# A change to a kernel

A Trainium2 kernel in Tile for eight cores. Each change is traced through the code before it is run; then its result is given, and at the end why.

## The inputs

From the reference program:

~~~python
kernel_name = 'mk_cond_resid_d2_seqx_r2_f672d7'
_drawn_inputs = setup_float32
def setup_float32(seed: int=0):
    np.random.seed(seed)
    _w = jnp.asarray
    def _rec_inputs():
        import jax
        import jax.numpy as jnp
        _rk = jax.random.key(0)
        x = -0.000125 + 0.9999 * jax.random.normal(jax.random.fold_in(_rk, 1), (16, 512, 512), jnp.float32)
        _lenS = 512 - jax.random.randint(jax.random.fold_in(_rk, 7), (16,), 0, max(1, 512 // 4) + 1, jnp.int32)
        _lenS2 = 512 - jax.random.randint(jax.random.fold_in(_rk, 8), (16,), 0, max(1, 512 // 4) + 1, jnp.int32)
        cond_1024 = -0.00493535 + 1.00056 * jax.random.normal(jax.random.fold_in(_rk, 11), (16, 512), jnp.float32)
        return (x, cond_1024)
    x, cond_1024 = _rec_inputs()
    def _L0_cond_setup():
        import jax, jax.numpy as jnp
        import numpy as np
        import math
        N, T, D, H = (64, 256, 512, 512)
        key = jax.random.key(0)
        k1, k2, k3, k4 = jax.random.split(key, 4)
        x = jax.random.normal(k1, (N, T, D), dtype=jnp.float32)
        h0 = jax.random.normal(k2, (N, H), dtype=jnp.float32)
        Wx = jax.random.normal(k3, (D, 4 * H), dtype=jnp.float32) / math.sqrt(D)
        Wh = jax.random.normal(k4, (H, 4 * H), dtype=jnp.float32) / math.sqrt(H)
        b = jnp.zeros((4 * H,), dtype=jnp.float32)
        return {'x': x, 'h0': h0, 'Wx': Wx, 'Wh': Wh, 'b': b}
    _L0_cond_all = _L0_cond_setup()
    _L0_cond_in = {k: v for k, v in _L0_cond_all.items() if k in ('Wx', 'Wh', 'b')}
    del _L0_cond_all
    def _L1_cond_setup():
        import jax, jax.numpy as jnp
        import numpy as np
        N, T, D, H = (128, 256, 512, 512)
        key = jax.random.key(0)
        k1, k2, k3, k4 = jax.random.split(key, 4)
        x = jax.random.normal(k1, (N, T, D), dtype=jnp.float32)
        h0 = jax.random.normal(k2, (N, H), dtype=jnp.float32)
        Wx = jax.random.normal(k3, (D, H), dtype=jnp.float32) / np.sqrt(D)
        Wh = jax.random.normal(k4, (H, H), dtype=jnp.float32) / np.sqrt(H)
        b = jnp.zeros((H,), dtype=jnp.float32)
        return {'x': x, 'h0': h0, 'Wx': Wx, 'Wh': Wh, 'b': b}
    _L1_cond_all = _L1_cond_setup()
    _L1_cond_in = {k: v for k, v in _L1_cond_all.items() if k in ('Wx', 'Wh', 'b')}
    del _L1_cond_all
    return {'x': x, 'cond_1024': cond_1024, 'L0_cond_Wx': _L0_cond_in['Wx'], 'L0_cond_Wh': _L0_cond_in['Wh'], 'L0_cond_b': _L0_cond_in['b'], 'L1_cond_Wx': _L1_cond_in['Wx'], 'L1_cond_Wh': _L1_cond_in['Wh'], 'L1_cond_b': _L1_cond_in['b']}
def setup_float32(seed=0):
    import zlib
    import numpy as np
    out = dict(_drawn_inputs(seed))
    spreads = {'L0_cond_b': (0.0, 0.1), 'L1_cond_b': (0.0, 0.1)}
    factors = {}
    for name, (base, spread) in spreads.items():
        noise = np.random.default_rng([zlib.crc32(name.encode()), seed]).standard_normal(out[name].shape)
        drawn = base * np.exp(spread * noise) if base else spread * noise
        out[name] = jnp.asarray(drawn.astype(out[name].dtype))
    for name, factor in factors.items():
        out[name] = (out[name] * factor).astype(out[name].dtype)
    return out
def setup_inputs():
    return {k: jnp.asarray(v).astype(jnp.bfloat16) for k, v in setup_float32(0).items()}
~~~

## The kernel

This version passes the check below. Lines that stand in the diff are not repeated here, as marked.

~~~python
# ... lines 1 to 41 stand in the diff
        "cond_1024": (("core_b", "hbm"), None),
    }
class Streams:
    def __init__(self, tc, tag, engines):
        self.engines = engines
# ... lines 47 to 179 stand in the diff
            bank = B[m]
            free = {"g": ("Ag", j, t - 1), "f": ("Ao", j, t - 1), "o": ("Af", j, t)}[ty]
# ... lines 182 to 188 stand in the diff
            for n, g in enumerate(gates):
                c = COL[g] + j * 128
                d = ((t - lo) * 2 + SLOT[g] % 2) * NB
                fin_mm = last and n == len(gates) - 1
                end = fin_mm and t == hi - 1 and ty != "f"
                l0.add("pe", ("P" + ty, j, t), [("H", k, t - 1), free], lambda d=d, c=c, end=end: pe.matmul(
                    bank[:, d:d + NB], Wh0[:, k, c:c + 128], hid(t - 1, k), start=False, stop=end, skip_group_check=True), signal=fin_mm)
        def l0_ew(kind, j, t):
            p, q = t % 2, (t + 1) % 2
            gi = GI[j][p][:]
            by3 = gi.rearrange("p (d b three) -> p d b three", d=2, three=3)
            C3 = Ct[j][p][:].rearrange("p (b three) -> p b three", three=3)[:, :, 2]
            Cp = Ct[j][q][:].rearrange("p (b three) -> p b three", three=3)[:, :, 2]
            F, O, TT = FO[j][p][:, 0:NB], FO[j][p][:, NB:2 * NB], Tt[j][p]
# ... lines 203 to 211 stand in the diff
                l0.add("act", (kind, j, t), [("Po", j, t)], lambda: act.activation(O, B[4 + j][:, df + NB:df + 2 * NB], AF.Sigmoid))
            elif kind == "T":
                l0.add("act", (kind, j, t), [("S", j, t)], lambda: act.activation(TT[:], C3, AF.Tanh, scale=0.5))
            elif kind == "M":
                l0.add("dve", (kind, j, t), [("Af", j, t), ("S", j, t - 1)], lambda: dve.tensor_tensor(by3[:, 1, :, 2], F, Cp, ALU.mult))
            elif kind == "S":
                l0.add("dve", (kind, j, t), [("M", j, t), ("Ag", j, t)], lambda: dve.tensor_tensor_scan(
# ... lines 219 to 317 stand in the diff
~~~

## The check

Each version is built for the chip and then run in the instruction-level simulator with its race detector on. The run must end, and the outputs must be finite and agree with the reference within bounds. A version can fail by a data race, a semaphore race, a deadlock, NaN or inf, wrong values, a read of memory that it has not written, or a refusal by the build. The simulator fills memory that was never written with NaN and refuses most reads of bytes that still belong to an earlier tile. Tile gives a tile its slot at its first write; tiles of one tag take their slots in the order in which the code first writes them, while other ready work may be reordered; a deadlock over slots is found when the kernel is built.

## Change 1, to the kernel above

~~~diff
--- before.py
+++ after.py
@@ -1,41 +1,47 @@
 import concourse.bass as bass
 import concourse.tile as tile
 from concourse import mybir
-from concourse.kernels.custom_comms.mesh import tile_mesh_allgather_device
+from concourse.kernels.custom_comms.operand import get_peer_info
+from concourse.libnrt import ArmIdentity
+from concourse.masks import make_identity
 AF = mybir.ActivationFunctionType
 ALU = mybir.AluOpType
 BF = mybir.dt.bfloat16
 F32 = mybir.dt.float32
-GROUPS = [list(range(8))]
 NB = 4
 T = 512
-TB = 64
-NBLK = T // TB
-LAG = 2
+XB = 32
+NXB = T // XB
+GROUPS = [32] * 14 + [16] * 3 + [8, 4, 4]
+START = [sum(GROUPS[:i]) for i in range(len(GROUPS))]
+NG = len(GROUPS)
+NSB = 4
+XCHUNKS = [(1, 4), (4, 8), (8, 12), (12, 16)]
 ORDER = [
-    ("g", 2, 0, 0), ("g", 2, 3, 0), ("f", 2, 0, 0), ("g", 2, 2, 0), ("f", 2, 2, 0), ("f", 2, 3, 0), ("f", 0, 2, 0),
-    ("f", 0, 1, 0), ("f", 0, 0, 0), ("g", 0, 2, 0), ("g", 0, 0, 0), ("f", 3, 2, 0), ("g", 3, 0, 0), ("g", 3, 2, 0),
-    ("f", 0, 3, 0), ("f", 1, 2, 0), ("f", 1, 0, 0), ("f", 3, 0, 0), ("g", 1, 2, 0), ("g", 1, 0, 0), ("f", 3, 1, 0),
-    ("f", 1, 3, 0), ("g", 1, 3, 0), ("f", 3, 3, 0), ("g", 3, 3, 0), ("f", 1, 1, 0), ("f", 2, 1, 0), ("g", 0, 3, 0),
-    ("o", 1, 2, 0), ("o", 0, 2, 0), ("o", 3, 2, 0), ("o", 2, 2, 0), ("o", 1, 0, 0), ("g", 3, 1, 0), ("g", 1, 1, 0),
-    ("g", 0, 1, 0), ("g", 2, 1, 0), ("o", 2, 0, 0), ("o", 0, 0, 0), ("o", 3, 0, 0), ("o", 3, 1, 0), ("o", 0, 3, 0),
-    ("o", 2, 3, 0), ("o", 3, 3, 0), ("o", 2, 1, 0), ("o", 1, 1, 0), ("o", 1, 3, 0), ("o", 0, 1, 0),
+    ("g", 1, 1, 0), ("f", 1, 0, 0), ("g", 1, 0, 0), ("g", 1, 3, 0), ("f", 1, 1, 0), ("f", 1, 3, 0), ("f", 0, 0, 0),
+    ("g", 0, 0, 0), ("f", 0, 1, 0), ("g", 0, 1, 0), ("f", 0, 2, 0), ("f", 3, 1, 0), ("g", 3, 1, 0), ("g", 3, 0, 0),
+    ("f", 3, 3, 0), ("f", 3, 0, 0), ("f", 2, 1, 0), ("f", 1, 2, 0), ("f", 2, 0, 0), ("g", 2, 1, 0), ("f", 3, 2, 0),
+    ("g", 2, 0, 0), ("g", 3, 3, 0), ("f", 0, 3, 0), ("g", 2, 3, 0), ("f", 2, 3, 0), ("f", 2, 2, 0), ("g", 0, 3, 0),
+    ("o", 0, 1, 0), ("o", 1, 1, 0), ("o", 2, 1, 0), ("o", 3, 1, 0), ("o", 0, 0, 0), ("g", 1, 2, 0), ("g", 3, 2, 0),
+    ("g", 0, 2, 0), ("g", 2, 2, 0), ("o", 2, 0, 0), ("o", 1, 0, 0), ("o", 3, 0, 0), ("o", 1, 2, 0), ("o", 3, 2, 0),
+    ("o", 1, 3, 0), ("o", 3, 3, 0), ("o", 0, 3, 0), ("o", 2, 3, 0), ("o", 0, 2, 0), ("o", 2, 2, 0),
 ]
 SELF_LAST = [
-    1, 0, 1, 1,
+    1, 1, 0, 1,
 ]
 ACT_ORDER = [
-    ("Ao", 1, -1), ("T", 1, -1), ("Af", 2, 0), ("Af", 0, 0), ("Ag", 2, 0), ("Ag", 0, 0), ("Af", 3, 0),
-    ("Af", 1, 0), ("Ag", 3, 0), ("Ao", 2, 0), ("T", 2, 0), ("T", 0, 0), ("Ag", 1, 0), ("Ao", 0, 0),
+    ("Ao", 2, -1), ("T", 2, -1), ("Af", 1, 0), ("Af", 0, 0), ("Ag", 1, 0), ("Ag", 0, 0), ("Af", 3, 0),
+    ("Af", 2, 0), ("Ag", 3, 0), ("Ao", 1, 0), ("T", 1, 0), ("T", 0, 0), ("Ag", 2, 0), ("Ao", 0, 0),
     ("T", 3, 0), ("Ao", 3, 0),
 ]
 DVE_ORDER = [
-    ("H", 3, -1), ("H", 1, -1), ("M", 2, 0), ("M", 0, 0), ("S", 2, 0), ("S", 0, 0), ("M", 3, 0),
-    ("M", 1, 0), ("S", 3, 0), ("H", 2, 0), ("S", 1, 0), ("H", 0, 0),
+    ("H", 3, -1), ("H", 2, -1), ("M", 1, 0), ("M", 0, 0), ("S", 1, 0), ("S", 0, 0), ("M", 3, 0),
+    ("M", 2, 0), ("S", 3, 0), ("H", 1, 0), ("S", 2, 0), ("H", 0, 0),
 ]
 SLOT = {"g": 0, "i": 1, "f": 2, "o": 3}
 RG = 16
 COL = {"i": 0, "f": 512, "o": 1024, "g": 1536}
+ARMS = 128
 def input_shard_spec():
     return {
         "x": (("core_b", "hbm"), None, None),
@@ -47,133 +53,144 @@
         self.sem = {e: tc.alloc_semaphore(f"{tag}_{e}") for e in engines}
         self.count = {e: 0 for e in engines}
         self.pos = {}
-        self.seen = {e: {o: 0 for o in engines} for e in engines}
         self.ops = {e: [] for e in engines}
     def add(self, e, key, waits, fn, signal=True, own_last=False):
         if signal:
             self.count[e] += 1
-            self.pos[key] = (e, self.count[e])
+            self.pos[key] = (self.sem[e], self.count[e])
         self.ops[e].append((waits, fn, signal, own_last))
     def emit(self, e):
         eng = self.engines[e]
+        seen = {}
         for waits, fn, signal, own_last in self.ops[e]:
             need = {}
             for key in waits:
-                if key in self.pos:
-                    o, n = self.pos[key]
-                    if n > self.seen[e][o]:
-                        need[o] = max(need.get(o, 0), n)
-            for o, n in need.items():
-                self.seen[e][o] = n
-            items = sorted(need.items(), key=lambda it: (it[0] != e) != own_last)
-            for o, n in items[:-1]:
-                eng.wait_ge(self.sem[o], n)
+                sem, n = key[1:] if key[0] == "ext" else self.pos.get(key, (None, 0))
+                if n > seen.get(id(sem), 0):
+                    need[id(sem)] = (sem, max(n, need.get(id(sem), (sem, 0))[1]))
+            items = sorted(need.values(), key=lambda it: (it[0] is not self.sem[e]) != own_last)
+            for sem, n in items:
+                seen[id(sem)] = n
+            for sem, n in items[:-1]:
+                eng.wait_ge(sem, n)
             ins = fn()
             if items:
-                o, n = items[-1]
-                ins.wait_op(self.sem[o], n, "sem-ge")
+                ins.wait_op(items[-1][0], items[-1][1], "sem-ge")
             if signal:
                 ins.then_inc(self.sem[e], 1)
-        self.ops[e] = []
 def kernel(tc, ins, outs):
     nc = tc.nc
-    pe, act, dve = nc.tensor, nc.scalar, nc.vector
+    pe, act, dve, pool, sp = nc.tensor, nc.scalar, nc.vector, nc.gpsimd, nc.sync
     out = outs[0]
     pid = nc.partition_id()
-    with tc.sbuf_pool(name="sb", bufs=1) as sb, tc.psum_pool(name="ps", bufs=1) as ps:
+    with tc.sbuf_pool(name="sb", bufs=1) as sb, tc.psum_pool(name="ps", bufs=1) as ps, \
+            tc.tile_pool(name="dram", bufs=1, space=bass.MemoryType.DRAM) as dr:
         Wh0 = sb.tile([128, 4, 2048], BF, name="Wh0")
+        Wx0 = sb.tile([128, 4, 2048], BF, name="Wx0")
         Wh1 = sb.tile([128, 4, 512], BF, name="Wh1")
         Wx1 = sb.tile([128, 4, 512], BF, name="Wx1")
         ident = sb.tile([128, 128], BF, name="ident")
         ones = sb.tile([128, 128], BF, name="ones")
         b1m = sb.tile([128, 512], BF, name="b1m")
+        b0r = sb.tile([16, 128], BF, name="b0r")
+        b0f = sb.tile([128, 16], F32, name="b0f")
+        c0r = sb.tile([NB, 512], BF, name="c0r")
         c0T = sb.tile([128, 4, NB], BF, name="c0T")
-        xT = sb.tile([128, 4, NB, T], BF, name="xT")
+        xs0 = sb.tile([128, 512], BF, name="xs0")
+        xs = sb.tile([128, NXB, 512], BF, name="xs")
+        xT0 = sb.tile([128, 4, NB, XB], BF, name="xT0")
+        xT = sb.tile([128, NXB, 4, NB, XB], BF, name="xT")
         xW = sb.tile([128, T, 4, 16], BF, name="xW")
-        mine = [sb.tile([128, TB * 16], BF, name=f"mine{i}") for i in range(3)]
-        recv = [sb.tile([128, 8, TB * 16], BF, name=f"recv{i}") for i in range(2)]
-        hin = [sb.tile([128, TB * 16], BF, name=f"hin{i}") for i in range(3)]
-        x1 = sb.tile([128, TB, 16], BF, name="x1")
-        h1 = [sb.tile([128, TB, 16], BF, name=f"h1_{i}") for i in range(2)]
-        y = sb.tile([128, 4, NB, TB], BF, name="y")
+        Ht = sb.tile([128, T * 16], BF, name="Ht")
+        x1 = [sb.tile([128, 32, 16], BF, name=f"x1_{i}") for i in range(2)]
+        h1 = [sb.tile([128, 32, 16], BF, name=f"h1_{i}") for i in range(2)]
+        y = [sb.tile([128, 4, NB, 32], BF, name=f"y_{i}") for i in range(2)]
+        yt = [sb.tile([4 * n, 512], BF, name=f"yt{g}") for g, n in enumerate(GROUPS)]
+        gath = [dr.tile([3, 4 * n, 512], BF, name=f"gath{g}") if g < NG - NSB else sb.tile([4 * n, 3, 512], BF, name=f"gath{g}")
+                for g, n in enumerate(GROUPS)]
         GI = [[sb.tile([128, 24], F32, name=f"GI{j}{p}") for p in range(2)] for j in range(4)]
         FO = [[sb.tile([128, 2 * NB], F32, name=f"FO{j}{p}") for p in range(2)] for j in range(4)]
         Ct = [[sb.tile([128, 12], F32, name=f"C{j}{p}") for p in range(2)] for j in range(4)]
         Tt = [[sb.tile([128, NB], F32, name=f"T{j}{p}") for p in range(2)] for j in range(4)]
+        zero = sb.tile([128, 512], BF, name="zero")
         B = [ps.tile([128, 512], F32, name=f"B{i}") for i in range(8)]
-        from concourse.masks import make_identity
+        for b in range(NB):
+            act.dma_start(out=xs0[b * XB:(b + 1) * XB, :], in_=ins["x"][b, 0:XB, :])
+        Wx_v = ins["L0_cond_Wx"][:, :].rearrange("(k p) c -> p k c", p=128)
+        Wh_v = ins["L0_cond_Wh"][:, :].rearrange("(k p) c -> p k c", p=128)
+        for q in range(4):
+            sp.dma_start(out=Wx0[:, q, :], in_=Wx_v[:, q, :])
+        act.dma_start(out=b0r[:], in_=ins["L0_cond_b"][:].rearrange("(m p) -> m p", p=128))
+        act.dma_start(out=c0r[:], in_=ins["cond_1024"][:, :])
+        for q in range(4):
+            sp.dma_start(out=Wh0[:, q, :], in_=Wh_v[:, q, :])
         make_identity(nc, ident[:])
-        nc.gpsimd.memset(ones[:], 1.0)
-        nc.gpsimd.memset(b1m[:], 0.0)
-        for m in mine:
-            nc.gpsimd.memset(m[:], 0.0)
         for j in range(4):
             for p in range(2):
-                nc.gpsimd.memset(Ct[j][p][:], 0.0)
-                nc.gpsimd.memset(GI[j][p][:], 0.0)
-                nc.gpsimd.memset(GI[j][p][:].rearrange("p (d b three) -> p d b three", d=2, three=3)[:, 0, :, 1], 1.0)
-                nc.gpsimd.memset(GI[j][p][:].rearrange("p (d b three) -> p d b three", d=2, three=3)[:, 1, :, 0], 1.0)
-        with tc.sbuf_pool(name="setup", bufs=1) as su:
-            xs = su.tile([128, 4, NB, 512], BF, name="xs")
-            Wx0 = su.tile([128, 4, 2048], BF, name="Wx0")
-            b0 = su.tile([128, 16], BF, name="b0")
-            b0f = su.tile([128, 16], F32, name="b0f")
-            for q in range(4):
-                eng = nc.sync if q % 2 == 0 else nc.scalar
-                eng.dma_start(out=xs[:, q, :, :], in_=ins["x"][:, q * 128:(q + 1) * 128, :].rearrange("b p d -> p b d"))
-            nc.sync.dma_start(out=Wx0[:], in_=ins["L0_cond_Wx"][:, :].rearrange("(k p) c -> p k c", p=128))
-            nc.scalar.dma_start(out=Wh0[:], in_=ins["L0_cond_Wh"][:, :].rearrange("(k p) c -> p k c", p=128))
-            nc.sync.dma_start(out=Wh1[:], in_=ins["L1_cond_Wh"][:, :].rearrange("(k p) c -> p k c", p=128))
-            nc.scalar.dma_start(out=Wx1[:], in_=ins["L1_cond_Wx"][:, :].rearrange("(k p) c -> p k c", p=128))
-            nc.sync.dma_start(out=b1m[0:1, :], in_=ins["L1_cond_b"][:].unsqueeze(0))
-            with nc.allow_non_contiguous_dma("small transposed loads"):
-                nc.sync.dma_start(out=b0[:], in_=ins["L0_cond_b"][:].rearrange("(m p) -> p m", p=128))
-                for b in range(NB):
-                    nc.scalar.dma_start(out=c0T[:, :, b], in_=ins["cond_1024"][b, :].rearrange("(k p) -> p k", p=128))
-            dve.tensor_copy(b0f[:], b0[:])
-            dve.tensor_scalar_mul(b0f[:, 0:4], b0f[:, 0:4], 0.5)
-            nc.gpsimd.tensor_scalar_mul(Wx0[:, :, 0:512], Wx0[:, :, 0:512], 0.5)
-            nc.gpsimd.tensor_scalar_mul(Wh0[:, :, 0:512], Wh0[:, :, 0:512], 0.5)
-            nbank = 0
-            for q in range(4):
-                for b in range(NB):
-                    ptile = B[nbank % 8]
-                    for k in range(4):
-                        pe.matmul(ptile[:, k * 128:(k + 1) * 128], xs[:, q, b, k * 128:(k + 1) * 128], ident[:], start=True, stop=True)
-                    dst = xT[:, :, b, q * 128:(q + 1) * 128]
-                    src = ptile[:].rearrange("p (k t) -> p k t", k=4)
-                    if nbank % 2 == 0:
-                        dve.tensor_copy(dst, src)
-                    else:
-                        act.copy(dst, src)
-                    nbank += 1
-            for q in range(4):
-                for gi, g in enumerate("ifog"):
-                    for j in range(4):
-                        ptile = B[nbank % 8]
-                        c = COL[g] + j * 128
-                        for k in range(4):
-                            pe.matmul(ptile[:], Wx0[:, k, c:c + 128], xT[:, k, :, q * 128:(q + 1) * 128], start=(k == 0), stop=(k == 3))
-                        s = SLOT[g] * NB
-                        dst = xW[:, q * 128:(q + 1) * 128, j, s:s + NB].rearrange("p t b -> p b t")
-                        src = ptile[:].rearrange("p (b t) -> p b t", b=NB)
-                        bias = b0f[:, gi * 4 + j:gi * 4 + j + 1]
-                        if nbank % 2 == 0:
-                            dve.tensor_scalar_add(dst, src, bias)
-                        else:
-                            act.activation(dst, src, AF.Identity, bias=bias)
-                        nbank += 1
+                dve.memset(Ct[j][p][:], 0.0)
+                dve.memset(GI[j][p][:], 0.0)
+                dve.memset(GI[j][p][:].rearrange("p (d b three) -> p d b three", d=2, three=3)[:, 0, :, 1], 1.0)
+                dve.memset(GI[j][p][:].rearrange("p (d b three) -> p d b three", d=2, three=3)[:, 1, :, 0], 1.0)
+        pool.memset(ones[:], 1.0)
+        pool.memset(b1m[:], 0.0)
+        pool.memset(zero[:], 0.0)
+        for g in range(NG):
+            pool.memset(yt[g][:], 0.0)
+        pe.matmul(B[6][:, 0:16], b0r[:], ident[0:16, 0:16], start=True, stop=True)
+        dve.tensor_copy(b0f[:], B[6][:, 0:16])
+        dve.tensor_scalar_mul(b0f[:, 0:4], b0f[:, 0:4], 0.5)
+        for k in range(4):
+            pe.matmul(B[5][:, k * NB:(k + 1) * NB], c0r[:, k * 128:(k + 1) * 128], ident[0:NB, 0:NB], start=True, stop=True)
+        dve.tensor_copy(c0T[:], B[5][:, 0:16].rearrange("p (k b) -> p k b", k=4))
+        for k in range(4):
+            pe.matmul(B[4][:, k * 128:(k + 1) * 128], xs0[:, k * 128:(k + 1) * 128], ident[:], start=True, stop=True)
+        dve.tensor_copy(xT0[:].rearrange("p k b t -> p (k b t)"), B[4][:])
+        def project(src, j, n):
+            g = "ifog"[n // 4]
+            k = n % 4
+            c = COL[g] + j * 128
+            return pe.matmul(B[j][:, n // 4 * 128:(n // 4 + 1) * 128], Wx0[:, k, c:c + 128],
+                             src[:, k, :, :].rearrange("p b t -> p (b t)"), start=(k == 0), stop=(k == 3))
+        def evacuate(eng, blk, j, gi):
+            g = "ifog"[gi]
+            dst = xW[:, blk * XB:(blk + 1) * XB, j, SLOT[g] * NB:(SLOT[g] + 1) * NB].rearrange("p t b -> p b t")
+            src = B[j][:, gi * 128:(gi + 1) * 128].rearrange("p (b t) -> p b t", b=NB)
+            bias = b0f[:, gi * 4 + j:gi * 4 + j + 1]
+            half = 0.5 if g == "i" else 1.0
+            if eng is act:
+                return act.activation(dst, src, AF.Identity, bias=bias, scale=half)
+            return dve.tensor_scalar(dst, src, half, bias, ALU.mult, ALU.add)
+        for j in range(4):
+            for n in range(16):
+                project(xT0, j, n)
+            for gi in range(4):
+                evacuate(act if j % 2 == 0 else dve, 0, j, gi)
+        for k in range(4):
+            dve.tensor_scalar_mul(Wh0[:, k, 0:512], Wh0[:, k, 0:512], 0.5)
         l0 = Streams(tc, "l0", {"pe": pe, "act": act, "dve": dve})
         l1 = Streams(tc, "l1", {"pe": pe, "act": act, "dve": dve})
         fin = tc.alloc_semaphore("fin")
+        outsem = tc.alloc_semaphore("outsem")
+        sent = tc.alloc_semaphore("sent")
+        zsem = tc.alloc_semaphore("zsem")
+        xsem = [tc.alloc_semaphore(f"xsem{i}") for i in range(len(XCHUNKS))]
+        wsem = tc.alloc_semaphore("wsem")
+        xwsem = [None] + [tc.alloc_semaphore(f"xwsem{i}") for i in range(1, NXB)]
+        hsem = [tc.alloc_semaphore(f"hsem{g}") for g in range(NG)]
+        gsem = [tc.alloc_semaphore(f"gsem{g}") for g in range(NG)]
+        at = {}
+        for k in range(ARMS):
+            arm = ArmIdentity(k, n=ARMS)
+            at[arm.logical] = arm.pa
+        PAIR, GATHER = 8, 16
         def hid(t, k):
             if t < 0:
                 return c0T[:, k, :]
-            blk, tt = divmod(t, TB)
-            return mine[blk % 3][:, tt * 16 + k * NB:tt * 16 + (k + 1) * NB]
+            return Ht[:, t * 16 + k * NB:t * 16 + (k + 1) * NB]
         def group(m, t):
             lo = t - (t - 2 * m) % RG
             return max(lo, 0), min(lo + RG, T)
+        left = {}
         def l0_pe(ty, k, j, t):
             m = j if ty == "g" else 4 + j
             lo, hi = group(m, t)
@@ -182,7 +199,8 @@
             left[(ty, j, t)] = left.get((ty, j, t), 0) + 1
             if left[(ty, j, t)] == 1 and t == lo and ty != "o":
                 s0 = 0 if ty == "g" else 2 * NB
-                l0.add("pe", ("A", m, t), [free], lambda: pe.matmul(
+                arrived = [("ext", xwsem[blk], PAIR) for blk in range(lo // XB, (hi - 1) // XB + 1) if blk > 0]
+                l0.add("pe", ("A", m, t), [free] + arrived, lambda: pe.matmul(
                     bank[:, 0:(hi - lo) * 2 * NB], ident[:], xW[:, lo:hi, j, s0:s0 + 2 * NB], start=True, stop=False, skip_group_check=True), signal=False)
             last = left[(ty, j, t)] == 4
             gates = {"g": "gi", "f": "f", "o": "o"}[ty]
@@ -203,9 +221,9 @@
             dg = (t - group(j, t)[0]) * 2 * NB
             df = (t - group(4 + j, t)[0]) * 2 * NB
             if kind == "Ag":
-                for_out = bass.AP(gi.tensor, gi.offset + 2, [gi.ap[0], [11, 2], [3, NB]])
+                dst = bass.AP(gi.tensor, gi.offset + 2, [gi.ap[0], [11, 2], [3, NB]])
                 l0.add("act", (kind, j, t), [("Pg", j, t)], lambda: act.activation(
-                    for_out, B[j][:, dg:dg + 2 * NB].rearrange("p (d b) -> p d b", d=2), AF.Tanh))
+                    dst, B[j][:, dg:dg + 2 * NB].rearrange("p (d b) -> p d b", d=2), AF.Tanh))
             elif kind == "Af":
                 l0.add("act", (kind, j, t), [("Pf", j, t)], lambda: act.activation(F, B[4 + j][:, df:df + NB], AF.Sigmoid))
             elif kind == "Ao":
@@ -219,99 +237,155 @@
                     Ct[j][p][:], gi[:, 0:12], gi[:, 12:24], 0.0, ALU.mult, ALU.add), own_last=bool(SELF_LAST[j]))
             elif kind == "H":
                 l0.add("dve", (kind, j, t), [("T", j, t), ("Ao", j, t)], lambda: dve.tensor_tensor(hid(t, j), O, TT[:], ALU.mult))
-        left = {}
-        def plan_l0(t0):
-            for n in range(t0 - 1, t0 + TB + 2):
-                for ty, k, j, off in ORDER:
-                    if t0 <= n + off < t0 + TB:
-                        l0_pe(ty, k, j, n + off)
-                for kind, j, off in ACT_ORDER:
-                    if t0 <= n + off < t0 + TB:
-                        l0_ew(kind, j, n + off)
-                for kind, j, off in DVE_ORDER:
-                    if t0 <= n + off < t0 + TB:
-                        l0_ew(kind, j, n + off)
-        G = 32
+        for n in range(-2, T + 2):
+            for ty, k, j, off in ORDER:
+                if 0 <= n + off < T:
+                    l0_pe(ty, k, j, n + off)
+            for kind, j, off in ACT_ORDER + DVE_ORDER:
+                if 0 <= n + off < T:
+                    l0_ew(kind, j, n + off)
+        for blk in range(NXB):
+            ch = next((i for i, (lo, hi) in enumerate(XCHUNKS) if lo <= blk < hi), None)
+            if ch is None:
+                l1.add("act", ("tc", 0), [], lambda: act.copy(
+                    xT[:, 0].rearrange("p k b t -> p (k b t)"), xT0[:].rearrange("p k b t -> p (k b t)")))
+                continue
+            bank = B[4 + blk % 2]
+            for k in range(4):
+                l1.add("pe", ("tp", blk), [("ext", xsem[ch], 64), ("tc", blk - 2)], lambda bank=bank, k=k, blk=blk: pe.matmul(
+                    bank[:, k * 128:(k + 1) * 128], xs[:, blk, k * 128:(k + 1) * 128], ident[:], start=True, stop=True), signal=(k == 3))
+            l1.add("dve", ("tc", blk), [("tp", blk)], lambda bank=bank, blk=blk: dve.tensor_copy(
+                xT[:, blk].rearrange("p k b t -> p (k b t)"), bank[:]))
+            for j in range(4):
+                for n in range(16):
+                    l1.add("pe", ("pp", blk, j), [("tc", blk), ("ev", blk - 1, j)], lambda blk=blk, j=j, n=n: project(xT[:, blk], j, n),
+                           signal=(n == 15))
+                e = "act" if j % 2 == 0 else "dve"
+                for gi in range(4):
+                    l1.add(e, ("ev", blk, j), [("pp", blk, j)], lambda e=e, blk=blk, j=j, gi=gi: evacuate(act if e == "act" else dve, blk, j, gi),
+                           signal=(gi == 3))
         R = [B[0], B[1]]
         Y = [B[2], B[3]]
-        def plan_l1(blk, hsrc, dst):
-            t0 = blk * TB
-            hc, hp = h1[blk % 2], h1[(blk + 1) % 2]
-            l1.add("dve", ("x1", blk), [("Pp", blk - 1, TB // G - 1)], lambda: dve.tensor_tensor(
-                x1[:].rearrange("p t (k b) -> p t k b", k=4), hsrc[:].rearrange("p (t k b) -> p t k b", k=4, b=NB),
-                xT[:, :, :, t0:t0 + TB].rearrange("p k b t -> p t k b"), ALU.add))
-            for gi in range(TB // G):
-                gn = blk * (TB // G) + gi
-                bank = R[gn % 2]
+        for g, (t0, G) in enumerate(zip(START, GROUPS)):
+            blk, tb = divmod(t0, XB)
+            xg, hc, hp, yg, bank, Yb = x1[g % 2], h1[g % 2], h1[(g + 1) % 2], y[g % 2], R[g % 2], Y[g % 2]
+            hl = GROUPS[g - 1] - 1
+            l1.add("dve", ("x1", g), [("ext", hsem[g], PAIR), ("pr", g - 2), ("y", g - 2), ("tc", 0)],
+                   lambda xg=xg, blk=blk, tb=tb, t0=t0, G=G: dve.tensor_tensor(
+                       xg[:, 0:G, :].rearrange("p t (k b) -> p t k b", k=4),
+                       Ht[:, t0 * 16:(t0 + G) * 16].rearrange("p (t k b) -> p t k b", k=4, b=NB),
+                       xT[:, blk, :, :, tb:tb + G].rearrange("p k b t -> p t k b"), ALU.add))
+            o4 = [bank[:, 0:G * 16].rearrange("p (t c) -> p t c", c=16)[:, :, j * NB:(j + 1) * NB] for j in range(4)]
+            for j in range(4):
+                l1.add("pe", None, [("h", START[g - 1] - 1 if g > 0 else -1), ("ext", wsem, 48), ("ev", NXB - 1, 2), ("ev", NXB - 1, 3)],
+                       lambda o=o4[j], j=j, G=G: pe.matmul(
+                           o, b1m[:, j * 128:(j + 1) * 128], ones[:, 0:G * NB].rearrange("p (t b) -> p t b", b=NB),
+                           start=(j == 0), stop=False, skip_group_check=True), signal=False)
+            for j in range(4):
+                for k in range(4):
+                    l1.add("pe", ("pr", g), [("x1", g)], lambda o=o4[j], j=j, k=k, xg=xg, G=G: pe.matmul(
+                        o, Wx1[:, k, j * 128:(j + 1) * 128], xg[:, 0:G, k * NB:(k + 1) * NB],
+                        start=False, stop=False, skip_group_check=True), signal=(j == 3 and k == 3))
+            for tl in range(G):
+                t = t0 + tl
                 for j in range(4):
-                    o4 = bank[:].rearrange("p (t c) -> p t c", c=16)[:, :, j * NB:(j + 1) * NB]
-                    l1.add("pe", None, [("h", (gn - 1) * G - 1)], lambda o4=o4, j=j: pe.matmul(
-                        o4, b1m[:, j * 128:(j + 1) * 128], ones[:, 0:128].rearrange("p (t b) -> p t b", b=NB),
-                        start=(j == 0), stop=False, skip_group_check=True), signal=False)
-                for j in range(4):
-                    o4 = bank[:].rearrange("p (t c) -> p t c", c=16)[:, :, j * NB:(j + 1) * NB]
                     for k in range(4):
-                        l1.add("pe", ("Pp", blk, gi), [("x1", blk)], lambda o4=o4, j=j, k=k, gi=gi: pe.matmul(
-                            o4, Wx1[:, k, j * 128:(j + 1) * 128], x1[:, gi * G:(gi + 1) * G, k * NB:(k + 1) * NB],
-                            start=False, stop=False, skip_group_check=True), signal=(j == 3 and k == 3))
-                for tt in range(G):
-                    tl = gi * G + tt
-                    t = t0 + tl
-                    for j in range(4):
-                        for k in range(4):
-                            def mm(j=j, k=k, tt=tt, tl=tl, t=t, bank=bank):
-                                if t == 0:
-                                    rhs = c0T[:, k, :]
-                                elif tl == 0:
-                                    rhs = hp[:, TB - 1, k * NB:(k + 1) * NB]
-                                else:
-                                    rhs = hc[:, tl - 1, k * NB:(k + 1) * NB]
-                                return pe.matmul(bank[:, tt * 16 + j * NB:tt * 16 + (j + 1) * NB], Wh1[:, k, j * 128:(j + 1) * 128], rhs,
-                                                 start=False, stop=(tt == G - 1 and j == 3 and k == 3), skip_group_check=True)
-                            l1.add("pe", ("r", t), [("h", t - 1)], mm, signal=(j == 3 and k == 3))
-                    l1.add("act", ("h", t), [("r", t)], lambda tt=tt, tl=tl, bank=bank: act.activation(hc[:, tl, :], bank[:, tt * 16:(tt + 1) * 16], AF.Tanh))
-            l1.add("dve", ("y", blk), [("h", t0 + TB - 1), ("tr", blk - 1, 3, 1)], lambda: dve.tensor_tensor(
-                y[:].rearrange("p k b t -> p t k b"), x1[:].rearrange("p t (k b) -> p t k b", k=4),
-                hc[:].rearrange("p t (k b) -> p t k b", k=4), ALU.add))
-            for m in range(2):
-                for k in range(4):
-                    l1.add("pe", ("tr", blk, k, m), [("y", blk), ("cp", blk - 1, m)], lambda m=m, k=k: pe.matmul(
-                        Y[m][:, k * 128:(k + 1) * 128], y[:, k, 2 * m:2 * m + 2, :].rearrange("p b t -> p (b t)"), ident[:],
-                        start=True, stop=True, skip_group_check=True), signal=(k == 3))
-                l1.add("dve", ("cp", blk, m), [("tr", blk, 3, m)], lambda m=m: dve.tensor_copy(
-                    dst[:].rearrange("p (m c) -> p m c", m=2)[:, m, :], Y[m][:]))
-        tiles0 = [Wh0, ident, xW] + B
+                        def mm(j=j, k=k, tl=tl, t=t, G=G, bank=bank, hc=hc, hp=hp, hl=hl):
+                            if t == 0:
+                                rhs = c0T[:, k, :]
+                            elif tl == 0:
+                                rhs = hp[:, hl, k * NB:(k + 1) * NB]
+                            else:
+                                rhs = hc[:, tl - 1, k * NB:(k + 1) * NB]
+                            return pe.matmul(bank[:, tl * 16 + j * NB:tl * 16 + (j + 1) * NB], Wh1[:, k, j * 128:(j + 1) * 128], rhs,
+                                             start=False, stop=(tl == G - 1 and j == 3 and k == 3), skip_group_check=True)
+                        l1.add("pe", ("r", t), [("h", t - 1)], mm, signal=(j == 3 and k == 3))
+                l1.add("act", ("h", t), [("r", t), ("y", g - 2)], lambda tl=tl, bank=bank, hc=hc: act.activation(
+                    hc[:, tl, :], bank[:, tl * 16:(tl + 1) * 16], AF.Tanh))
+            l1.add("dve", ("y", g), [("h", t0 + G - 1), ("tr", g - 2)], lambda yg=yg, xg=xg, hc=hc, G=G: dve.tensor_tensor(
+                yg[:].rearrange("p k b t -> p k (b t)")[:, :, 0:NB * G].rearrange("p k (b t) -> p t k b", b=NB),
+                xg[:, 0:G, :].rearrange("p t (k b) -> p t k b", k=4),
+                hc[:, 0:G, :].rearrange("p t (k b) -> p t k b", k=4), ALU.add))
+            for k in range(4):
+                l1.add("pe", ("tr", g), [("y", g), ("cp", g - 2)], lambda yg=yg, k=k, G=G, Yb=Yb: pe.matmul(
+                    Yb[0:NB * G, k * 128:(k + 1) * 128], yg[:, k].rearrange("p b t -> p (b t)")[:, 0:NB * G], ident[:],
+                    start=True, stop=True, skip_group_check=True), signal=(k == 3))
+            l1.add("dve", ("cp", g), [("tr", g)], lambda g=g, G=G, Yb=Yb: dve.tensor_copy(yt[g][:], Yb[0:NB * G, :]))
+        rest = [zero, Wh0, Wx0, Wh1, Wx1, ident, ones, b1m, b0f, c0T, xs, xT0, xT, xW, Ht] + x1 + h1 + y + B
         for j in range(4):
             for p in range(2):
-                tiles0 += [GI[j][p], FO[j][p], Ct[j][p], Tt[j][p]]
-        tiles1 = [Wh1, Wx1, ident, ones, b1m, xT, x1, y] + B[0:4]
-        for s in range(NBLK + LAG):
-            has0 = s < NBLK
-            blk1 = s - LAG
-            tiles = [mine[s % 3]]
-            if has0:
-                plan_l0(s * TB)
-                tiles += tiles0 + [mine[(s - 1) % 3] if s > 0 else c0T]
-            if blk1 >= 0:
-                plan_l1(blk1, hin[blk1 % 3], mine[s % 3])
-                tiles += [a for a in tiles1 if all(a is not o for o in tiles)]
-                tiles += [hin[blk1 % 3], h1[blk1 % 2]] + ([h1[(blk1 + 1) % 2]] if blk1 > 0 else [c0T])
-            with tc.tile_critical(done={(fin, 3): tiles}):
-                for name, eng in (("pe", pe), ("act", act), ("dve", dve)):
-                    if has0:
-                        with eng.If(pid >= 4):
-                            l0.emit(name)
-                    if blk1 >= 0:
-                        with eng.If(pid < 4):
-                            l1.emit(name)
-                    eng.drain().then_inc(fin, 1)
-            tile_mesh_allgather_device(
-                tc, recv[s % 2][:], mine[s % 3][:], "R p f -> S p R f", replica_groups=GROUPS)
-            if has0:
-                nc.sync.dma_start(out=hin[s % 3][:].unsqueeze(1), in_=recv[s % 2][:, bass.ds((pid + 4) % 8, 1), :])
-            if blk1 >= 0:
-                src = recv[s % 2][:].rearrange("p r (m d) -> p r m d", m=2)
-                for bb in range(2):
-                    for r in range(4):
-                        dsto = out[4 * r:4 * r + 4, blk1 * TB:(blk1 + 1) * TB, :].rearrange("(m bb) t d -> bb t m d", bb=2)[bb]
-                        (nc.sync if r % 2 == 0 else nc.gpsimd).dma_start(out=dsto, in_=src[bb * 64:(bb + 1) * 64, r])
+                rest += [GI[j][p], FO[j][p], Ct[j][p], Tt[j][p]]
+        done = {(fin, 5): rest}
+        for g in range(NG):
+            done[(outsem, g + 1)] = [yt[g], gath[g]]
+        with tc.tile_critical(done=done):
+            for name, eng in (("pe", pe), ("act", act), ("dve", dve)):
+                with eng.If(pid >= 4):
+                    l0.emit(name)
+                with eng.If(pid < 4):
+                    l1.emit(name)
+                eng.drain().then_inc(fin, 1)
+            for i, (lo, hi) in enumerate(XCHUNKS):
+                for b in range(NB):
+                    sp.dma_start(out=xs[b * XB:(b + 1) * XB, lo:hi, :],
+                                 in_=ins["x"][b, lo * XB:hi * XB, :].rearrange("(n t) d -> t n d", t=XB)).then_inc(xsem[i], 16)
+                if i == 0:
+                    sp.dma_start(out=Wx1[:], in_=ins["L1_cond_Wx"][:, :].rearrange("(k p) c -> p k c", p=128)).then_inc(wsem, 16)
+                    sp.dma_start(out=Wh1[:], in_=ins["L1_cond_Wh"][:, :].rearrange("(k p) c -> p k c", p=128)).then_inc(wsem, 16)
+                    sp.dma_start(out=b1m[0:1, :], in_=ins["L1_cond_b"][:].unsqueeze(0)).then_inc(wsem, 16)
+            for s, n in [(q, 64) for q in xsem] + [(wsem, 48)]:
+                sp.wait_ge(s, n)
+            sp.drain().then_inc(fin, 1)
+            for arm in pool.switch_core_id(n=ARMS):
+                rank = arm.logical % 8
+                chip = arm.logical - rank
+                def send(dst, src, sem, to, engines):
+                    peer = get_peer_info(arm.pa, at[chip + to])
+                    mask = peer.peer_dma_mask
+                    assert mask.bit_count() == engines, (arm, to, hex(mask))
+                    pool.remote_dma(dst, src, remote_sem=sem, local_sem=sent, pid=peer.peer_pid,
+                                    routing_id=peer.peer_routing_id, dma_engine_mask=mask)
+                    return engines
+                def clear():
+                    for g in range(NG - NSB, NG):
+                        pool.memset(gath[g][:], 0.0)
+                    for g in range(NG - NSB):
+                        pool.dma_start(out=gath[g][:].rearrange("r p d -> p r d"),
+                                       in_=zero[0:4 * GROUPS[g], :].unsqueeze(1).to_broadcast([4 * GROUPS[g], 3, 512])).then_inc(zsem, 16)
+                    pool.wait_ge(zsem, 16 * (NG - NSB))
+                    pool.drain()
+                total = 0
+                if rank >= 4:
+                    clear()
+                    for g, (t0, G) in enumerate(zip(START, GROUPS)):
+                        pool.wait_ge(l0.sem["dve"], max(l0.pos[("H", k, t0 + G - 1)][1] for k in range(4)))
+                        sl = Ht[:, t0 * 16:(t0 + G) * 16]
+                        total += send(sl, sl, hsem[g], rank - 4, PAIR)
+                    pool.sem_inc(outsem, NG)
+                else:
+                    for blk in range(1, NXB):
+                        pool.wait_ge(l1.sem["act"], l1.pos[("ev", blk, 2)][1])
+                        pool.wait_ge(l1.sem["dve"], l1.pos[("ev", blk, 3)][1])
+                        sl = xW[:, blk * XB:(blk + 1) * XB].rearrange("p t j c -> p (t j c)")
+                        total += send(sl, sl, xwsem[blk], rank + 4, PAIR)
+                    if rank > 0:
+                        clear()
+                    for g in range(NG):
+                        pool.wait_ge(l1.sem["dve"], l1.pos[("cp", g)][1])
+                        if rank == 0:
+                            pool.wait_ge(gsem[g], 3 * GATHER)
+                        else:
+                            dst = gath[g][rank - 1] if g < NG - NSB else gath[g][:, rank - 1]
+                            total += send(dst, yt[g][:], gsem[g], 0, GATHER)
+                        pool.sem_inc(outsem, 1)
+                if total:
+                    pool.wait_ge(sent, total)
+            pool.drain().then_inc(fin, 1)
+        for g, (t0, G) in enumerate(zip(START, GROUPS)):
+            for b in range(NB):
+                sp.dma_start(out=out[b, t0:t0 + G, :], in_=yt[g][b * G:(b + 1) * G, :])
+            if g < NG - NSB:
+                sp.dma_start(out=out[4:16, t0:t0 + G, :], in_=gath[g][:].rearrange("r (b t) d -> (r b) t d", b=NB))
+            else:
+                for b in range(NB):
+                    sp.dma_start(out=out[4:16, t0:t0 + G, :].rearrange("(r b) t d -> b t r d", b=NB)[b], in_=gath[g][b * G:(b + 1) * G])
~~~

### Trace

1. Hunks in order.
   - Header: `GROUPS` becomes 20 time groups, with `XB = 32`, `NXB = 16`, `NSB = 4`; `ORDER`, `SELF_LAST`, `ACT_ORDER`, `DVE_ORDER` are permuted.
   - `Streams`: `pos` holds (semaphore, count), `seen` is local to `emit`, and "ext" waits appear.
   - Tiles: `Ht`, `xs`, `xs0`, `xT0`, `yt`, `gath` (DRAM or SBUF), paired `x1`/`h1`/`y`; `mine`, `recv`, `hin` go.
   - Setup: PE transposes of bias, state and x block 0; only block 0 is projected into `xW`.
   - `l0_pe`: the "A" matmul also waits on `xwsem`.
   - `l0_ew`: a rename only.
   - l1: transposes in B[4..5], projections in B[0..3], then 20 recurrent groups.
   - Critical: one section, with remote DMAs replacing allgathers; `fin`, `outsem`, `sent`, `zsem`, `hsem`, `gsem`.
   - Output: DMAs from `yt` and `gath`.

2. Group arithmetic. 14·32 + 3·16 + 8 + 4 + 4 = 512 and NG = 20. Groups 0–15 use DRAM `gath`; 16–19 start at 480, 496, 504, 508 with sizes 16, 8, 4, 4. Offsets `tb` are 0, 16, 24, 28 in block 15, so no group crosses a 32-step block.

3. SBUF bytes per partition. Wh0, Wx0, xs, xT and Ht take 16384 each = 81920; xW 65536 gives 147456. Wh1 and Wx1 add 8192: 155648. `yt` 20·1024: 176128. SBUF `gath` 4·3072: 188416. x1, h1, y 6144: 194560. xs0, xT0, b1m, c0r, zero 5120: 199680. The rest (ident, ones, b0r, b0f, c0T and the gate tiles) is about 2.4 KiB: about 202080. The limit is about 212992, so it fits. PSUM is still eight banks.

4. New l0 order: does it deadlock? All 16 "f" entries precede the first "o", so `("Af", j, t)` never depends on a later PE entry. g for j=2 finishes after o(·,1) and o(0,0), which need only Af1 and Af0, first among the step's own ACT entries. f(2,1) needs H(2,t-1); DVE puts H2(-1) second, needing Ao2(-1) and T2(-1), which ACT puts first. T2(-1) needs S2 of the previous trip, behind Ag2 of that trip. H1 needs T1 and Ao1; S3 before it needs Ag3, which ACT issues before Ao1. S2 needs Ag2, and T0 in front of Ag2 needs S0, earlier on DVE. No cycle. Bank reuse is held by `free`: Ag(t-1), Ao(t-1), Af(t).

5. Does `emit` lose a wait? `pos.get(key, (None, 0))` gives n=0 for missing keys, skipped. Keys are resolved after all adds, so planning ACT and DVE after PE changes nothing. All items but the last become `wait_ge`, and the last goes on the instruction. Nothing is lost.

6. Setup operands. `b0r` [16,128] against `ident[0:16,0:16]` gives [128,16] in B[6]; columns gi·4+j match "ifog" and `COL`. `c0r` [4,128] slices give [128,4]. xs0 row b·32+t transposes to column (b t). Gate i evacuates as 0.5·src + 0.5·b, and Wh0's i columns are halved by DVE. GpSimd touches only SBUF and DRAM. Values match the old scheme.

7. l1 projection on ranks 0–3. `xsem[ch]` gets 4·16 = 64 and is awaited at 64. Block 1 uses B[5], block 2 B[4], block 3 B[5] after tc(1). `pp` for block 1 finds no `("ev",0,j)`; Tile orders the setup read before the section. Block 15 waits ev(14,j). Each start clears the bank's bits, as the Trainium skill's PSUM page says, but the earlier gate's sum is already complete and data is kept. The evacuation waits for n==15.
   Only gi==3 signals. Is a wait on ("ev",blk,2) enough for j=0? ACT and DVE queues are strict FIFO per the Trainium skill, and the signalled one is last, so the earlier j lies behind it.

8. xW travel. Rank r waits ACT and DVE, then sends block 1..15 with `xwsem[blk]`; rank r+4 waits `PAIR` = 8 in "A". For g, m=3 the group starting at t=22 spans 22..37: blk 0 and 1, so xwsem[1] is awaited. Blocks 1..15 on ranks 4–7 have no other writer. Source and destination are the same address and size. The printed assert ties 8 to the mask; the mask values themselves are not shown.

9. Ht travel. Rank r+4 waits for the maximum DVE count of H(k, t0+G-1) over k; all earlier H precede in DVE order. Rank r's `x1` waits `hsem[g]` ≥ 8. x1 on DVE also reads `xT[:, blk]` written by DVE without a direct wait. For g=0 it is block 0, written by ACT with ("tc",0) waited. For g=1, y(0) stands before x1(1) and waited h(31), which followed PE's wait on DVE's ev(15,3), later than all tc. That closes the same-engine read.

10. l1 loop and banks. Group 0 bias waits ev(15,2) and ev(15,3), freeing B[0..3], and wsem 48 from three DMAs. Group 2 reuses B[0] after h(START[1]-1) = h(31), the last read of group 0. Y banks: tr(g) waits cp(g-2). x1 waits pr(g-2) and y(g-2); h waits y(g-2); y waits tr(g-2). `hp[:, hl]` is the last row of the prior group. At G=4, y is packed b·4+t on 16 columns, and PE reads the same first 16. Every reuse has a wait.

11. Gather. Ranks 1–3 send `yt[g]` into rank 0's `gath[g][rank-1]`, or `gath[g][:, rank-1]` for g≥16; three senders give 48 and rank 0 waits `3 * GATHER` = 48, the full count, so no partial mix. Before sending, cp(g) is awaited. Other ranks clear their gath: zsem 16·16 = 256 awaited whole, then drain. yt is memset on all cores, so ranks 4–7 read written bytes. `outsem` reaches g+1 only after group g is in place; `fin` gets PE, ACT, DVE, SP, Pool = 5. `sent` is awaited only in total: 160 on ranks 4–7, 440 on ranks 1–3, 120 on rank 0.

12. Global cycle? Ranks 0–3 send all xW before gathering; xW needs no Ht. Ranks 4–7 need only xW. Rank 0 needs its peers' yt, which need only Ht. No cycle.

13. Output. DRAM `(r b)` merges with stride 4n·512 and lands in batches 4..15; the SBUF form indexes b·G..(b+1)·G. Correct on rank 0. Ranks 1–7 now write zeros or their own batch into the first four rows, where formerly every core wrote the full result. Whether only core 0's output is compared is not printed. The zero fills look made for finite, ignored copies, but they do not prove it.

14. Weighing. No ordering, space, bank or index fault was found. The riskiest new access is the remotely written `Ht` read by `x1`, closed by `("ext", hsem[g], PAIR)`. Remaining doubts are the engine-count asserts, remote DMA into a DRAM tile, and which core's output is checked; if all cores were compared, values would be wrong. The forecast is a pass.

Verdict before the run: it passes the check (chance of passing: 77 in 100).

### Result

The version passed the check.

## Why change 1 passed

A near version failed with a data race:

~~~text
concourse.bass_interp.WorkerRaceCondition: Worker process crashed during simulation: 1 (exit code 1)
Worker 1 raised bass_rust.RaceCondition: Multi-core race on gath16_168: prior op issued by core 0, current op issued by core 3 (detected on core 0)
WRITE(gath16_168) without proper synchronization with prior op WRITE(gath16_168) which is core 0 Pool instruction #28, but this WRITE is only synchronized with core 0 Pool instructions through #4.
Prior Instruction I-283 :  PL Memset out=[dt.bfloat16@gath16_168_set:[[1536, 64], [1, 1536]]] mode=Const constant=0  update:S[Pool_88]+=2 layer=timed_kernel
[cut]
~~~

From that version to this one:

~~~diff
--- before.py
+++ after.py
@@ -137,6 +137,4 @@
         for g in range(NG):
             pool.memset(yt[g][:], 0.0)
-            if g >= NG - NSB:
-                pool.memset(gath[g][:], 0.0)
         pe.matmul(B[6][:, 0:16], b0r[:], ident[0:16, 0:16], start=True, stop=True)
         dve.tensor_copy(b0f[:], B[6][:, 0:16])
@@ -350,8 +348,11 @@
                     return engines
                 def clear():
+                    for g in range(NG - NSB, NG):
+                        pool.memset(gath[g][:], 0.0)
                     for g in range(NG - NSB):
                         pool.dma_start(out=gath[g][:].rearrange("r p d -> p r d"),
                                        in_=zero[0:4 * GROUPS[g], :].unsqueeze(1).to_broadcast([4 * GROUPS[g], 3, 512])).then_inc(zsem, 16)
                     pool.wait_ge(zsem, 16 * (NG - NSB))
+                    pool.drain()
                 total = 0
                 if rank >= 4:
~~~

The place most easily broken is rank 0's `gath` tiles, which ranks 1 to 3 fill from outside through `send(dst, yt[g][:], gsem[g], 0, GATHER)`. Those senders wait for their own `cp` count and for nothing from core 0, so a write that core 0 itself makes to `gath` in setup, before its own `gsem` wait, is unordered with the arriving data.

The near version had one: `pool.memset(gath[g][:], 0.0)` in setup, on every core. The message names that write, core 0 Pool memset I-283 on gath16 (64 partitions of 1536 elements, that is 4·16 rows of 3·512). It says core 3's write was synchronized only through Pool #4, while the memset is #28. The cut message does not print the current instruction; in the printed code the only write core 3 makes to core 0's `gath` is the `remote_dma` in `send`.

The passing version moves the memset into `clear()`, called under `if rank >= 4:` and `if rank > 0:`. Rank 0 skips it, so its `gath` has remote writers only. Its reads follow `pool.wait_ge(gsem[g], 3 * GATHER)`, 48, and then the `outsem` increment. On other ranks `gath` is written only locally, and `pool.drain()` stands before the `outsem` increments.

The rule, a remote write must be ordered after a prior local write of the same bytes, comes from the message.

On a chip. No chip run of this version is shown, and a pass in the simulator leaves that open.

The trace in hindsight. The forecast was right. Step 11 decided the gather, but only in part: it recorded "Other ranks clear their gath" and the count of 48, without asking whether core 0 itself writes the tile before remote data arrives. Step 8 did ask that for `xW` ("have no other writer"), and step 14 named `Ht` as riskiest.

No step's conclusion proved false here. In step 13, 4n·512 is the stride of `r` alone; the merged `(r b)` steps by n·512, and the landing in batches 4..15 stands.

The pass settles, for the simulator, the `mask.bit_count()` asserts, remote writes into the DRAM `gath` tiles, and step 13's doubt over ranks 1 to 7 writing an incomplete result. The mask values rested on unseen code.

To carry over. When a change lets other cores write a tile remotely, list every local write to that tile on the receiving core, setup clears included. For each one to the same bytes that comes before the receiver's own wait for the arriving data, either the sender waits for it or the receiver must not make it.
